# A change to a kernel

A Trainium2 kernel in raw Bass. Each change is traced through the code before it is run; then its result is given, and at the end why.

## The inputs

From the reference program:

~~~python
kernel_name = 'mk_adaln_d1_jaxref_r4_e1a56e'
~~~

The reference program's inputs, by name, type and shape:

~~~text
L0_attn_x: float32 [4, 2048, 256]
L0_attn_w_qkv: float32 [256, 768]
L0_attn_w_proj: float32 [256, 256]
L0_attn_b_proj: float32 [256]
L0_ffn_gate_w: float32 [8, 256]
L0_ffn_w_gate: float32 [8, 256, 352]
L0_ffn_w_up: float32 [8, 256, 352]
L0_ffn_w_down: float32 [8, 352, 256]
L0_ffn_sw_gate: float32 [256, 704]
L0_ffn_sw_up: float32 [256, 704]
L0_ffn_sw_down: float32 [704, 256]
L0_c: float32 [4, 256]
L0_wmod: float32 [256, 1536]
~~~

## The kernel

This version passes the check below. Parts that the changes do not touch are left out, as marked.

~~~python
from contextlib import ExitStack
import numpy as np
import concourse.bass as bass
from concourse import mybir
F32 = mybir.dt.float32
BF16 = mybir.dt.bfloat16
U32 = mybir.dt.uint32
ALU = mybir.AluOpType
ACT = mybir.ActivationFunctionType
AX = mybir.AxisListType
ds = bass.ds
P = 128
B, S, D = 4, 2048, 256
DC = D // P
H, HD = 16, 16
HALF = HD // 2
ST = 512
TPS = ST // P
SPB = S // ST
# ... lines 20 to 29 left out
SCALE = HD ** -0.5
# ... lines 31 to 38 left out
NST = B * SPB
# ... lines 40 to 42 left out
def rope_tables():
    inv = (np.float32(1.0) / np.float32(10000.0) ** (np.arange(0, HD, 2, dtype=np.float32) / np.float32(HD))).astype(np.float32)
    t = np.arange(S, dtype=np.float32)[:, None] * inv[None, :]
    cos, sin = np.cos(t).astype(np.float32), np.sin(t).astype(np.float32)
    def tiled(a):
        return np.ascontiguousarray(a.reshape(NT, P, HD).transpose(1, 0, 2))
    return tiled(np.concatenate([cos, cos], 1)), tiled(np.concatenate([-sin, sin], 1))
def block_kernel(nc, x, w_qkv, w_proj, b_proj, gate_w, w_gate, w_up, w_down, sw_gate, sw_up, sw_down,
# ... lines 51 to 63 left out
    qk_dram = nc.dram_tensor("qk_parts", (GROUPS, 2, 3, HG * HD, S), BF16, kind="Internal").ap()
    v_dram = nc.dram_tensor("v_ones", (GROUPS * S, HG * VW), F32, kind="Internal").ap()
    o_dram = nc.dram_tensor("attn_out", (GROUPS * S, HG * HD), F32, kind="Internal").ap()
    x1_dram = nc.dram_tensor("x_mid", (B * S, D), F32, kind="Internal").ap()
    h2_dram = nc.dram_tensor("h2_t", (B * SPB * P, DC * ST), F32, kind="Internal").ap()
    rows_dram = nc.dram_tensor("expert_rows", (E * REGION, D), F32, kind="Internal").ap()
    made_dram = nc.dram_tensor("expert_made", (NB * ST, D), F32, kind="Internal").ap()
    with ExitStack() as whole:
        def keep(name, shape, dt):
            return whole.enter_context(nc.sbuf_tensor(name, shape, dt))
        C = dict(
            ident=keep("ident", [P, P], F32), ident_b=keep("ident_b", [P, P], BF16),
# ... lines 76 to 79 left out
            which=keep("which_all", [P, NST * TOPK, TPS], F32),
            rank=keep("rank_all", [P, NST * TOPK, TPS], F32),
            weight=keep("weight_all", [P, NST * TPS, TOPK], F32),
            count=keep("count", [P, E], F32),
            made_at=keep("made_at", [P, NST * TOPK, TPS], U32),
# ... lines 85 to 93 left out
def setup_stage(nc, C, ident_dram, cond, wmod, gate_w):
    with ExitStack() as ctx:
        def sb(name, shape, dt=F32):
            return ctx.enter_context(nc.sbuf_tensor(name, shape, dt))
        def sem(name):
            return ctx.enter_context(nc.semaphore(name))
# ... lines 100 to 120 left out
        products = sem("su_products")
        ident, ident_b, mod_t = C["ident"], C["ident_b"], C["mod_t"]
# ... lines 123 to 125 left out
        def _(sp):
            sp.dma_start(c_row[:, :], cond).then_inc(loaded, 16)
            sp.dma_start(ident[:, :], ident_dram).then_inc(loaded, 16)
# ... lines 129 to 131 left out
        def _(act):
# ... lines 133 to 135 left out
        def _(v):
            v.wait_ge(exp_done, 1)
            v.tensor_scalar(c_den[:, :], c_exp[:, :], 1.0, None, ALU.add).then_inc(dve, 1)
# ... lines 139 to 142 left out
            v.tensor_copy(ident_b[:, :], ident[:, :])
# ... lines 144 to 149 left out
            v.wait_ge(products, 1)
# ... lines 151 to 153 left out
            v.tensor_scalar(m, m, 1.0, None, ALU.add)
            v.wait_ge(products, 2)
# ... lines 156 to 162 left out
            for b in range(B):
                v.scalar_tensor_tensor(C["ga"][:, b, :], sign[:, b, 0, :], -1.0, mag[:, b, 0, :], ALU.add, ALU.mult)
                for half in range(2):
                    v.scalar_tensor_tensor(C["gb"][:, 2 * b + half, :], sign[:, b, 1, :], -1.0, mag[:, b, 1, :],
                                           ALU.add, ALU.mult)
            v.wait_ge(products, 3)
            v.tensor_copy(C["sb"][:, :, :], ps_g[:, :, 0, :])
            v.tensor_scalar(C["cb"][:, :, :], ps_g[:, :, 1, :], 1.0, None, ALU.add)
        @block.tensor
        def _(pe):
            pe.wait_ge(loaded, 16 * loads)
            pe.wait_ge(dve, 3)
            for c in range(DC):
                pe.transpose(ps_gw[:, c, :], gw_row[:, c * P:(c + 1) * P], ident[0:E, 0:E])
            for c in range(DC):
                last = pe.transpose(ps_t[:, c, :], c_silu[:, c * P:(c + 1) * P], ident[0:B, 0:B])
# ... lines 179 to 184 left out
            last.then_inc(products, 1)
            for pair in ((GA, GB), (SB_, CB)):
# ... lines 187 to 190 left out
                        for c in range(DC):
                            last = pe.matmul(ps_g[:, b, i, :], c_rep[:, c * B + b, :], wmod_sb[:, c, g * D:(g + 1) * D],
                                             start=(c == 0), stop=(c == DC - 1))
                last.then_inc(products, 1)
# ... lines 195 to 201 stand in the diff
        def ps(name, shape, dt=F32):
            return ctx.enter_context(nc.psum_tensor(name, shape, dt))
        def sem(name):
            return ctx.enter_context(nc.semaphore(name))
        ident, mod_t = C["ident"], C["mod_t"]
        cos = sb("cos", [P, NT, HD])
        sin = sb("sin", [P, NT, HD])
        wqkv = sb("wqkv", [P, DC, 3 * D])
        x_in = sb("x_in", [P, 2, TPS, D])
        stats = sb("stats", [P, TPS, 6])
        mv = sb("mv", [P, TPS, 2])
        var = sb("var", [P, TPS])
        rstd = sb("rstd", [P, TPS])
# ... lines 215 to 224 stand in the diff
        ps_qk = ps("ps_qk", [P, 2, QK])
        ps_v = ps("ps_v", [P, 2, QK])
        ps_x = ps("ps_x", [P, 2, QC, P])
        held = sem("p1_held")
# ... lines 229 to 241 left out
        rope_done = sem("p1_rope")
        sum_done = sem("p1_sum")
        turned = sem("p1_turned")
# ... lines 245 to 247 left out
        part3 = sem("p1_part3")
        qk_stored = [sem(f"p1_qk_stored{i}") for i in range(2)]
        v_stored = [sem(f"p1_v_stored{i}") for i in range(2)]
        QK_DMAS, V_DMAS = 2 * QC, GPB
# ... lines 252 to 258 stand in the diff
            def body(b, last_batch):
# ... lines 260 to 266 stand in the diff
                        row = b * (GPB * S) + (hg * S + s * ST)
# ... lines 268 to 274 stand in the diff
                            g = b * GPB + (hc * 2 + half)
                            dst = qk_dram[ds(g, 1), side, :, :, s * ST:(s + 1) * ST]
                            sp.dma_start(dst.rearrange("o n r t -> r (o n) t"),
                                         parts[half * 64:half * 64 + 64, slot, :, c, :]) \
                                .then_inc(qk_stored[slot], 16)
# ... lines 280 to 286 stand in the diff
            with sp.Fori(0, B - 1) as b:
                body(b, False)
            body(B - 1, True)
            for slot in range(2):
                sp.wait_ge(qk_stored[slot], 16 * QK_DMAS * (NST // 2 + 1))
                sp.wait_ge(v_stored[slot], 16 * V_DMAS * (NST // 2 + 1))
        @block.gpsimd
        def _(pool):
            pool.memset(v_out[:, :, :, :, :].rearrange("p a t h w -> p (a t h w)"), 0.0).then_inc(pool_own, 1)
            pool.wait_ge(pool_own, 1)
# ... lines 297 to 304 stand in the diff
                pool.tensor_scalar(var[:, :], mv[:, :, 1], EPS, None, ALU.add).then_inc(pool_own, 1)
                pool.wait_ge(pool_own, u + 3)
# ... lines 307 to 340 stand in the diff
                for t in range(TPS):
                    last = v.bn_stats(stats[:, t, :], x_in[:, slot, t, :])
                last.then_inc(dve_own, 1)
                v.wait_ge(dve_own, u + 1)
                stand_alone(v, held)
                for t in range(TPS):
                    last = v.bn_aggr(mv[:, t, :], stats[:, t, :])
                last.then_inc(stat_done, 1)
            def normalise(u, slot):
                v.wait_ge(rstd_done, u + 1)
                for t in range(TPS):
                    ins = v.tensor_scalar(xn[:, slot, t, :], x_in[:, slot, t, :], mv[:, t, 0:1], rstd[:, t:t + 1],
                                          ALU.subtract, ALU.mult)
                    ins.then_inc(xn_done, 1)
                v.wait_ge(xn_done, (u + 1) * TPS)
                v.sem_inc(x_read, 1)
            def rope(u, t, tile):
                n = u * TPS + t
# ... lines 359 to 366 stand in the diff
                                sin[:, tile, 0:HALF].unsqueeze(1).to_broadcast([P, G, HALF]), ALU.mult)
                v.tensor_tensor(s[:, :, HALF:HD], src[:, :, 0:HALF],
                                sin[:, tile, HALF:HD].unsqueeze(1).to_broadcast([P, G, HALF]), ALU.mult) \
                    .then_inc(rope_done, 1)
            def leave(u, t, slot):
# ... lines 372 to 402 stand in the diff
            act.sem_inc(v_done, 2)
            def modulate(u, slot, b):
                for c in range(DC):
                    act.wait_ge(ht_turned, u * DC + (c + 1))
                    stand_alone(act, held)
                    act.activation(h_t[:, slot, c, :], ps_ht[:, c, :], ACT.Identity,
                                   bias=mod_t[:, M_SA + c, ds(b, 1)], scale=mod_t[:, M_CA + c, ds(b, 1)]) \
                        .then_inc(ht_done, 1)
            def take_v(u, t, slot, turn):
                if t == 0:
                    act.wait_ge(v_stored[slot], turn * (16 * V_DMAS))
                act.wait_ge(qk_done, u * TPS + (t + 1))
                act.activation(v_out[:, slot, t, :, 0:HD],
                               ps_v[:, t % 2, 0:D].rearrange("p (h d) -> p h d", d=HD), ACT.Copy).then_inc(v_done, 1)
# ... lines 417 to 455 stand in the diff
                    for t in range(TPS):
                        if c == 0:
                            pe.wait_ge(xn_done, u * TPS + (t + 1))
                        last = pe.transpose(ps_ht[:, c, t * P:(t + 1) * P], xn[:, slot, t, c * P:(c + 1) * P], ident[:, :])
                    last.then_inc(ht_turned, 1)
            def products(u, t, slot):
# ... lines 462 to 468 stand in the diff
                              start=(c == 0), stop=(c == DC - 1))
                for c in range(DC):
                    last = pe.matmul(ps_v[:, t % 2, 0:D], h_t[:, slot, c, t * P:(t + 1) * P], wqkv[:, c, QK:3 * D],
                                     start=(c == 0), stop=(c == DC - 1))
# ... lines 473 to 501 stand in the diff
    POSITIONS = [(qt, kc) for qt in reversed(range(NQ)) for kc in range(TPS * (qt + 1))]
    NPOS = len(POSITIONS)
    STEPS = 2 * NPOS
    LAST_OF = [u for u, (qt, kc) in enumerate(POSITIONS) if kc == TPS * (qt + 1) - 1]
    LATE = TPS * (NQ - 1)
    PIECES = [(kt, qi, h) for kt in reversed(range(NQ)) for qi in reversed(range(TPS * kt, NT)) for h in range(HG)]
    LATE_END = 1 + max(i for i, (kt, qi, h) in enumerate(PIECES) if qi >= LATE)
    LATE_LAG = 8
    ITEMS = ["turn rest"] + PIECES[:LATE_END + LATE_LAG] + ["turn late"] + PIECES[LATE_END + LATE_LAG:]
    NITEM = len(ITEMS)
    COUNT = ((HG * TPS, LATE, TPS), (HG * LATE, 0, LATE))
# ... lines 513 to 537 stand in the diff
        def ps(name, shape, dt=F32):
            return ctx.enter_context(nc.psum_tensor(name, shape, dt))
        def sem(name):
            return ctx.enter_context(nc.semaphore(name))
        ident, ident_b = C["ident"], C["ident_b"]
# ... lines 543 to 555 left out
        o_out = sb("o_out", [P, 2, TPS * HG, HD])
# ... lines 557 to 563 left out
        qk_in = [[sem(f"p2_in{s}_{r}") for r in range(NQ)] for s in range(2)]
# ... lines 565 to 573 left out
        max_in = [[sem(f"p2_max{s}_{l}") for l in range(2)] for s in range(2)]
# ... lines 575 to 581 left out
        def _(sp):
            def load_region(g, slot, r):
                cols = slice(r * ST, (r + 1) * ST)
                for stack, side, which in ((k_st, 1, KPART), (q_st, 0, QPART)):
                    for i, part in enumerate(which):
                        sp.dma_start(stack[i * HD:(i + 1) * HD, slot, :, cols],
                                     qk_dram[ds(g, 1), side, part, :, cols].rearrange("o (h d) t -> d (o h) t", d=HD)) \
# ... lines 589 to 607 left out
            def body(it, par, loads, maxima):
                g = it * 2 + par
                store_max(g, par, 1)
                for k in range(NQ):
                    if k == 2 and maxima:
                        store_max(g + 1, 1 - par, 0)
                    if loads:
                        sp.wait_ge(scored, g * STEPS + 2 * (LAST_OF[k] + 1))
                        load_region(g + 2, par, NQ - 1 - k)
                    store_o(g, k)
                if loads:
                    sp.wait_ge(pv_done, g * NPOS + (NPOS + PSLOTS))
                    load_v(g + 2, par)
# ... lines 621 to 627 left out
            with sp.Fori(0, GROUPS // 2 - 1) as it:
# ... lines 629 to 635 left out
        def _(pool):
# ... lines 637 to 647 left out
        def _(act):
            act.sem_inc(exp_done, 2)
            act.sem_inc(o_copied, 1)
            def copy_o(g, k):
                act.wait_ge(pv_done, g * NPOS + (LAST_OF[k] + 1 + PSLOTS))
                act.wait_ge(o_turned, g * NQ + (k + 1))
                act.activation(o_t[:, k % 2, :], ps_o[:, :], ACT.Copy).then_inc(o_copied, 1)
            with act.Fori(0, GROUPS) as g:
                for u, (qt, kc) in enumerate(POSITIONS):
                    j = max(0, kc - TPS * qt)
                    for pair in range(2):
                        act.wait_ge(scored, g * STEPS + (2 * u + pair + 1))
                        if pair == 0:
                            act.wait_ge(pv_done, g * NPOS + (u + 1))
# ... lines 662 to 667 left out
        def _(v):
# ... lines 669 to 671 left out
            def piece(gm, what, count):
                kt, qi, h = what
                w = min(ST, (qi + 1) * P - kt * ST)
                dst = piece_late[:, h * TPS + qi - LATE, kt:kt + 1] if qi >= LATE else \
                    piece_rest[:, h * LATE + qi, kt:kt + 1]
# ... lines 677 to 691 left out
            def item(gm, i, base, stored):
                count_slot[0] = (i + 1) % 2
                what = ITEMS[i]
                if what == "turn rest":
# ... lines 696 to 698 left out
                elif what == "turn late":
# ... lines 700 to 706 left out
            def divide(g, k):
                v.wait_ge(o_turned, g * NQ + (k + 1 + 2))
                flat = ps_t[:, :, :].rearrange("p t (h w) -> p (t h) w", w=VW)
                v.reciprocal(o_inv[:, k % 2, :], flat[:, :, HD]).then_inc(inv_own, 1)
                v.wait_ge(inv_own, g * NQ + (k + 1))
                v.wait_ge(o_stored[k % 2], g * (16 * NQ // 2) + 16 * (k // 2 + 1))
                v.tensor_tensor(o_out[:, k % 2, :, :], flat[:, :, 0:HD],
                                o_inv[:, k % 2, :].unsqueeze(2).to_broadcast([P, TPS * HG, HD]), ALU.mult) \
                    .then_inc(o_done, 1)
            def body(it, par, maxima):
                g = it * 2 + par
                base = g * NITEM + (NITEM - 1)
                stored = ((max_in[par][0], (it + 1) * (16 * MAX_DMAS)),
                          (max_in[1 - par][1], (it + 1) * (16 * MAX_DMAS)))
                for u in range(NPOS):
# ... lines 722 to 726 left out
                if maxima:
                    negate(g + 1, 1, base + NITEM)
                divide(g, NQ - 1)
            for i in range(1, NITEM):
                item(0, i, -1, (None, None))
            negate(0, 1, NITEM - 1)
            with v.Fori(0, GROUPS // 2 - 1) as it:
# ... lines 734 to 738 left out
        def _(pe):
# ... lines 740 to 742 left out
            def item(gm, i, base, slot, turn):
                bank = (i + 1) % 2
                what = ITEMS[i]
                pe.wait_ge(m_taken, base + i + 1)
                if isinstance(what, str):
                    l = 1 if what == "turn rest" else 0
                    pe.wait_ge(max_own, (gm - l) * 2 + (l + 1))
                    stand_alone(pe, held)
                    pe.transpose(ps_m[0:COUNT[l][0], bank, 0:P], nmax[l][:, :], ident[:, :]).then_inc(m_done, 1)
                    return
                kt, qi, h = what
                if i == 1 or ITEMS[i - 1][0] != kt:
                    pe.wait_ge(qk_in[slot][kt], turn * (16 * LOADS))
                w = min(ST, (qi + 1) * P - kt * ST)
                diag = kt == qi // TPS
                last = pe.matmul(ps_m[:, bank, 0:w], q_st[0:ROWS, slot, h, qi * P:(qi + 1) * P],
                                 k_st[0:ROWS, slot, h, kt * ST:kt * ST + w], start=True, stop=not diag)
# ... lines 760 to 762 left out
            def scores(g, u, slot, pair):
                qt, kc = POSITIONS[u]
                diag = kc >= TPS * qt
                j = max(0, kc - TPS * qt)
                pe.wait_ge(exp_done, g * STEPS + (2 * u + pair + 1))
                for hh in range(2):
                    h = 2 * pair + hh
                    last = pe.matmul(ps_s[:, pair, hh, j * P:ST],
                                     k_st[0:ROWS + MROWS, slot, h, kc * P:(kc + 1) * P],
                                     q_st[0:ROWS + MROWS, slot, h, qt * ST + j * P:(qt + 1) * ST],
# ... lines 773 to 777 left out
            def values(g, u, slot, pair):
                qt, kc = POSITIONS[u]
                j = max(0, kc - TPS * qt)
                if kc == 0:
                    pe.wait_ge(o_copied, g * NQ + (NQ - 1 - qt + 1))
                pe.wait_ge(exp_done, g * STEPS + (2 * u + pair + 1 + 2))
                for h in (2 * pair, 2 * pair + 1):
                    last = pe.matmul(ps_o[h * VW:(h + 1) * VW, j * P:ST], vs[:, slot, kc, h * VW:(h + 1) * VW],
                                     probs[:, u % PSLOTS, h, j * P:ST], start=(kc == 0),
                                     stop=(kc == TPS * (qt + 1) - 1), skip_group_check=True)
                if pair == 1:
                    last.then_inc(pv_done, 1)
            def turn_o(g, k):
                pe.wait_ge(o_copied, g * NQ + (k + 1 + 1))
                pe.wait_ge(o_done, g * NQ + (k + 1))
                for t in range(TPS):
                    last = pe.transpose(ps_t[:, t, :], o_t[:, k % 2, t * P:(t + 1) * P], ident[:, :])
                last.then_inc(o_turned, 1)
            def body(it, par, maxima):
                g = it * 2 + par
                base = g * NITEM + (NITEM - 1)
                credits = 1 if par else 0
                for u, (qt, kc) in enumerate(POSITIONS):
                    if u == 0:
# ... lines 802 to 817 stand in the diff
                        turn_o(g, LAST_OF.index(u - 2))
                turn_o(g, NQ - 1)
            for i in range(1, NITEM):
                item(0, i, -1, 0, 1)
            pe.wait_ge(max_in[0][0], 16 * MAX_DMAS)
            for pair in range(2):
                scores(0, 0, 0, pair)
            with pe.Fori(0, GROUPS // 2 - 1) as it:
# ... lines 826 to 829 left out
def middle_stage(nc, C, o_dram, x_flat, w_proj, b_proj, iota_dram, x1_dram, h2_dram,
                 rows_dram):
    FIRST, LAST = -4, NST
    RSLOTS = 4
    def steps_of(run, engine):
        def within(u):
            return lambda k: 0 <= u + k < NST
        for u in range(FIRST, SPB):
            run(u // SPB, u % SPB, within(u))
        with engine.Fori(1, B - 1) as b:
            for s in range(SPB):
                run(b, s, lambda k: True)
        for u in range((B - 1) * SPB, LAST + 1):
            run(u // SPB, u % SPB, within(u))
    with ExitStack() as ctx:
        def sb(name, shape, dt=F32):
            return ctx.enter_context(nc.sbuf_tensor(name, shape, dt))
        def ps(name, shape, dt=F32):
            return ctx.enter_context(nc.psum_tensor(name, shape, dt))
        def sem(name):
            return ctx.enter_context(nc.semaphore(name))
        ident, ga, gate_t, sb_row, cb_row = (C[k] for k in ("ident", "ga", "gate_t", "sb", "cb"))
# ... lines 852 to 913 left out
        turned = sem("p3_turned")
# ... lines 915 to 936 left out
        def _(sp):
# ... lines 938 to 940 left out
            def load(u, slot, b, part):
                sp.wait_ge(o_read, u + 1)
                sp.wait_ge(xb_done, u + 1)
                for hg in range(GPB):
                    sp.dma_start(o_in[:, slot, :, hg * HG * HD:(hg + 1) * HG * HD],
                                 o_dram[ds(b * (GPB * S) + (hg * S + part * ST), ST), :]
                                 .rearrange("(t p) d -> p t d", p=P)).then_inc(in_done[slot], 16)
                sp.dma_start(x_in[:, slot, :, :], x_flat[ds(u * ST, ST), :].rearrange("(t p) d -> p t d", p=P)) \
                    .then_inc(in_done[slot], 16)
            def run(b, s, has):
                u = b * SPB + s
                if has(4):
                    load(u + 4, s % 2, b + 1, s)
                if has(2):
                    sp.wait_ge(x1_done, u + 3)
                    sp.dma_start(x1_dram[ds((u + 2) * ST, ST), :].rearrange("(t p) d -> p t d", p=P), x1[:, s % 2, :, :]) \
                        .then_inc(x1_stored[s % 2], 16)
                if has(1):
                    sp.wait_ge(h2_done, u * DC + (2 * DC + 2))
                    sp.dma_start(h2_dram[ds((u + 1) * P, P), :], h2[:, (s + 1) % 2, :, :].rearrange("p c t -> p (c t)")) \
                        .then_inc(h2_stored[(s + 1) % 2], 16)
# ... lines 962 to 964 left out
            steps_of(run, sp)
            for slot in range(2):
                sp.wait_ge(x1_stored[slot], 16 * (NST // 2 + 1))
                sp.wait_ge(h2_stored[slot], 16 * (NST // 2 + 1))
        @block.gpsimd
        def _(pool):
# ... lines 971 to 993 left out
            def run(b, s, has):
                u = b * SPB + s
                slot = s % 2
                turn = b * 2 + (s // 2 + 2)
                if has(2):
                    pool.wait_ge(in_done[slot], turn * (16 * IN_DMAS))
                    stand_alone(pool, held)
                    pool.tensor_tensor(xb[:, slot, :, :], x_in[:, slot, :, :],
                                       bga[:, ds(b + (s + 2) // SPB, 1), :].to_broadcast([P, TPS, D]), ALU.add) \
                        .then_inc(xb_done, 1)
                if has(1):
                    pool.wait_ge(stat_done, u + 2)
                    stand_alone(pool, held)
                    pool.tensor_scalar(var[:, :], mv[:, :, 1], EPS, None, ALU.add).then_inc(pool_own, 1)
                    pool.wait_ge(pool_own, u + 4)
                    pool.tensor_tensor(rstd[:, :], var[:, :], power[:, :], ALU.pow).then_inc(rstd_done, 1)
                if has(2):
                    pool.wait_ge(xb_done, u + 3 + 2)
                    pool.wait_ge(y_done, u + 3 + 1)
                    pool.wait_ge(x1_stored[slot], turn * 16)
# ... lines 1014 to 1020 left out
        def _(act):
            act.sem_inc(ot_done, 2)
            act.sem_inc(h2_done, 2)
            def run(b, s, has):
                u = b * SPB + s
                if has(3):
                    act.wait_ge(ot_read, u + 4)
                    act.wait_ge(o_read, u + 4 + 2)
                    for c in range(DC):
                        act.activation(o_t[:, (s + 1) % 2, c, :], ps_o[:, c, :], ACT.Copy).then_inc(ot_done, 1)
# ... lines 1031 to 1033 left out
                if has(1):
                    act.wait_ge(h2_stored[(s + 1) % 2], b * 32 + (16 * ((s + 1) // 2) + 16))
                    for c in range(DC):
                        act.wait_ge(turned, u * DC + (c + 1 + DC))
                        act.activation(h2[:, (s + 1) % 2, c, :], ps_h[:, c, :], ACT.Copy).then_inc(h2_done, 1)
            steps_of(run, act)
        @block.vector
        def _(v):
# ... lines 1042 to 1061 left out
            def normalise(u, slot, rslot, b):
                v.wait_ge(rstd_done, u + 1)
                for t in range(TPS):
                    last = v.tensor_scalar(xn[:, t, :], x1[:, slot, t, :], mv[:, t, 0:1], rstd[:, t:t + 1],
                                           ALU.subtract, ALU.mult)
                last.then_inc(x1_read, 1)
                v.wait_ge(x1_read, u + 1 + 2)
                v.tensor_tensor(scaled[:, :, :], xn[:, :, :], cb_row[:, ds(b, 1), :].to_broadcast([P, TPS, D]),
                                ALU.mult).then_inc(scale_done, 1)
                v.wait_ge(scale_done, u + 1)
                v.wait_ge(rows_out, u + 1)
                v.tensor_tensor(rows[:, rslot, :, :], scaled[:, :, :], sb_row[:, ds(b, 1), :].to_broadcast([P, TPS, D]),
                                ALU.add).then_inc(rows_done, 1)
# ... lines 1075 to 1101 left out
            def choose(u):
# ... lines 1103 to 1128 left out
                v.tensor_tensor(chosen[:, :, :], hit[:, 0, :, :], hit[:, 1, :, :], ALU.add).then_inc(chosen_done, 1)
                assert n[0] == ROUTE
            def run(b, s, has):
# ... lines 1132 to 1147 left out
        def _(pe):
            pe.sem_inc(o_read, 2)
            pe.sem_inc(ot_read, 1)
            def front(u, slot, turn):
                pe.wait_ge(in_done[slot], turn * (16 * IN_DMAS))
# ... lines 1153 to 1164 left out
            def back(u, slot, rslot):
                pe.wait_ge(rows_done, u + 1)
                pe.wait_ge(h2_done, u * DC + DC)
                for c in range(DC):
                    for t in range(TPS):
                        last = pe.transpose(ps_h[:, c, t * P:(t + 1) * P], rows[:, rslot, t, c * P:(c + 1) * P], ident[:, :])
                    last.then_inc(turned, 1)
# ... lines 1172 to 1186 left out
            def run(b, s, has):
                u = b * SPB + s
                if has(-1):
                    ranks(u - 1)
                if has(3):
                    front(u + 3, (s + 1) % 2, b * 2 + ((s + 3) // 2 + 1))
                if has(1):
                    back(u + 1, (s + 1) % 2, (s + 1) % RSLOTS)
# ... lines 1195 to 1197 left out
def expert_stage(nc, C, rows_dram, made_dram, steps_dram, plan_dram, w_gate, w_up, w_down):
# ... lines 1199 to 1202 left out
    with ExitStack() as ctx:
        def sb(name, shape, dt=F32):
            return ctx.enter_context(nc.sbuf_tensor(name, shape, dt))
        def ps(name, shape, dt=F32):
            return ctx.enter_context(nc.psum_tensor(name, shape, dt))
        def sem(name):
            return ctx.enter_context(nc.semaphore(name))
        ident, count = C["ident"], C["count"]
# ... lines 1211 to 1238 left out
        ps_x = ps("ps_x4", [P, DC, ST])
# ... lines 1240 to 1256 left out
        def _(sp):
# ... lines 1258 to 1268 left out
            def load(j, slot, reused):
# ... lines 1270 to 1285 left out
            def body(it, slots, last):
                for slot in slots:
                    j = it * 2 + slot
                    if not last:
                        load(j + 1, 1 - slot, True)
                    sp.wait_ge(made_done, j + 2)
                    sp.dma_start(made_dram[ds(j * ST, ST), :].rearrange("(t p) d -> p t d", p=P), made[:, slot, :, :]) \
                        .then_inc(made_stored[slot], 16)
# ... lines 1294 to 1301 left out
        def _(pool):
            pool.memset(zeros[:, :, :].rearrange("p t d -> p (t d)"), 0.0).then_inc(zeroed, 1)
        @block.scalar
        def _(act):
            act.sem_inc(silu_done, 2)
            act.sem_inc(xt_done, DC)
            def copy_x(j, slot):
                for c in range(DC):
                    act.wait_ge(x_turned, j * DC + (c + 1 + DC))
                    act.activation(x_t[:, slot, c, :], ps_x[:, c, :], ACT.Copy).then_inc(xt_done, 1)
            def body(it, slots, last):
                for slot in slots:
                    j = it * 2 + slot
                    for i, (f, m) in enumerate(CHUNKS):
                        half = (slot + i) % 2
                        act.wait_ge(gu_done, j * NC + (i + 1))
                        act.wait_ge(hid_done, j * NC + (i + 1))
                        act.activation(act_g[0:m, half, :], ps_g[0:m, half, :], ACT.Silu).then_inc(silu_done, 1)
                        if i == 1 and not last:
                            copy_x(j + 1, 1 - slot)
# ... lines 1322 to 1326 left out
        def _(v):
# ... lines 1328 to 1367 left out
            def body(it, slots):
                for slot in slots:
                    j = it * 2 + slot
                    for i, (f, m) in enumerate(CHUNKS):
                        half = (slot + i) % 2
                        v.wait_ge(silu_done, j * NC + (i + 1 + 2))
                        v.wait_ge(down_done, j * NC + (i + 1))
                        v.tensor_tensor(hid[0:m, i, :], act_g[0:m, half, :], ps_u[0:m, half, :], ALU.mult) \
                            .then_inc(hid_done, 1)
                    v.wait_ge(down_done, j * NC + 2 * NC)
                    v.wait_ge(made_stored[slot], it * 16 + 16)
                    v.tensor_copy(made[:, slot, :, :], ps_d[:, :, :]).then_inc(made_done, 1)
# ... lines 1380 to 1383 left out
        def _(pe):
            pe.sem_inc(x_turned, DC)
            pe.sem_inc(down_done, NC)
            def turn(j, slot, turn_no):
# ... lines 1388 to 1415 left out
            def body(it, slots, last):
                for slot in slots:
                    j = it * 2 + slot
                    for i in range(NC):
                        up(j, i, slot, it + 1)
                        if i > 0:
                            down(j, i - 1, slot)
                        if i == 1 and not last:
                            turn(j + 1, 1 - slot, it + (1 + slot))
                    down(j, NC - 1, slot)
# ... lines 1426 to 1429 left out
def shared_stage(nc, C, h2_dram, x1_dram, made_dram, sw_gate, sw_up, sw_down, out_flat):
# ... lines 1431 to 1435 left out
    with ExitStack() as ctx:
        def sb(name, shape, dt=F32):
            return ctx.enter_context(nc.sbuf_tensor(name, shape, dt))
        def ps(name, shape, dt=F32):
            return ctx.enter_context(nc.psum_tensor(name, shape, dt))
        def sem(name):
            return ctx.enter_context(nc.semaphore(name))
# ... lines 1443 to 1452 left out
        first = sb("first", [P, TPS, D])
# ... lines 1454 to 1483 left out
        def _(sp):
# ... lines 1485 to 1488 left out
            def load(u, slot):
                sp.wait_ge(h2_read, u + 1)
                sp.wait_ge(out_done, u + 1)
                sp.dma_start(h2[:, slot, :, :].rearrange("p c t -> p (c t)"), h2_dram[ds(u * P, P), :]) \
                    .then_inc(in_done[slot], 16)
                sp.dma_start(x1[:, slot, :, :], x1_dram[ds(u * ST, ST), :].rearrange("(t p) d -> p t d", p=P)) \
                    .then_inc(in_done[slot], 16)
            def body(it, last):
                for slot in range(2):
                    u = it * 2 + slot
                    if not (last and slot):
                        load(u + 1, 1 - slot)
                    sp.wait_ge(out_done, u + 1 + 2)
                    sp.dma_start(out_flat[ds(u * ST, ST), :].rearrange("(t p) d -> p t d", p=P), y_out[:, :, :]) \
                        .then_inc(stored, 16)
# ... lines 1504 to 1508 left out
            sp.wait_ge(stored, 16 * (NST + 1))
        @block.gpsimd
        def _(pool):
# ... lines 1512 to 1523 left out
            def body(it, last):
                for slot in range(2):
                    u = it * 2 + slot
                    if not (last and slot):
                        gather(u + 1, 1 - slot)
                    pool.wait_ge(in_done[slot], it * 32 + 32)
                    pool.wait_ge(gated_done, u + 1 + 1)
                    pool.wait_ge(stored, u * 16 + 16)
                    pool.tensor_tensor(y_out[:, :, :], gated[:, :, :], x1[:, slot, :, :], ALU.add).then_inc(out_done, 1)
# ... lines 1533 to 1537 left out
        def _(act):
# ... lines 1539 to 1547 left out
        def _(v):
# ... lines 1549 to 1564 left out
            with v.Fori(0, NST // 2) as it:
# ... lines 1566 to 1570 left out
                for slot in range(2):
# ... lines 1572 to 1582 left out
                    v.tensor_tensor(total[:, :, :], ps_d[:, slot, :, :], mix[:, :, :], ALU.add).then_inc(summed, 1)
# ... lines 1584 to 1588 left out
        def _(pe):
# ... lines 1590 to 1639 left out
~~~

## The check

Each version is built for the chip and then run in the instruction-level simulator with its race detector on. The run must end, and the outputs must be finite and agree with the reference within bounds. A version can fail by a data race, a semaphore race, a deadlock, NaN or inf, wrong values, a read of memory that it has not written, or a refusal by the build. The simulator fills memory that was never written with NaN and refuses most reads of bytes that still belong to an earlier tile.

## Change 1, to the kernel above

~~~diff
--- before.py
+++ after.py
@@ -195,7 +195,22 @@
 def qkv_stage(nc, C, x_flat, w_qkv, cos_dram, sin_dram, qk_dram, v_dram):
     QK = 2 * D
     QC = QK // P
-    NST = B * SPB
+    def steps_of(run, engine):
+        def around(b, s, has):
+            def tile(t, k):
+                back = 1 if t < k else 0
+                v = s - back
+                return (b * SPB + v, (t - k) % TPS, v % 2, b * 2 + (v // 2 + 1)) if has(-back) else None
+            return tile
+        def within(u):
+            return lambda k: 0 <= u + k < NST
+        for u in range(-1, SPB):
+            run(u // SPB, u % SPB, within(u)(1), around(u // SPB, u % SPB, within(u)))
+        with engine.Fori(1, B - 1) as b:
+            for s in range(SPB):
+                run(b, s, True, around(b, s, lambda k: True))
+        for u in range((B - 1) * SPB, NST + 1):
+            run(u // SPB, u % SPB, within(u)(1), around(u // SPB, u % SPB, within(u)))
     with ExitStack() as ctx:
         def sb(name, shape, dt=F32):
             return ctx.enter_context(nc.sbuf_tensor(name, shape, dt))
@@ -215,10 +230,10 @@
         power = sb("power", [P, TPS])
         xn = sb("xn", [P, 2, TPS, D])
         h_t = sb("h_t", [P, 2, DC, ST])
-        rot_c = sb("rot_c", [P, 2, QK])
-        rot_s = sb("rot_s", [P, 2, QK])
-        qk = sb("qk", [P, 2, QK])
-        rest = sb("rest", [P, 2, QC, P])
+        rot_c = sb("rot_c", [P, TPS, QK])
+        rot_s = sb("rot_s", [P, TPS, QK])
+        qk = sb("qk", [P, TPS, QK])
+        rest = sb("rest", [P, TPS, QC, P])
         parts = sb("parts", [P, 2, 3, QC, ST], BF16)
         v_out = sb("v_out", [P, 2, TPS, H, VW])
         ps_ht = ps("ps_ht", [P, DC, ST])
@@ -252,7 +267,7 @@
         block = ctx.enter_context(nc.Block())
         @block.sync
         def _(sp):
-            def load(u, slot, turn):
+            def load(u, slot):
                 sp.wait_ge(x_read, u + 1)
                 sp.dma_start(x_in[:, slot, :, :], x_flat[ds(u * ST, ST), :].rearrange("(t p) d -> p t d", p=P)) \
                     .then_inc(x_loaded[slot], 16)
@@ -260,7 +275,7 @@
                 for s in range(SPB):
                     u = b * SPB + s
                     if not (last_batch and s == SPB - 1):
-                        load(u + 1, (s + 1) % 2, None)
+                        load(u + 1, (s + 1) % 2)
                     slot = s % 2
                     sp.wait_ge(v_done, (u + 1) * TPS + 2)
                     for hg in range(GPB):
@@ -268,7 +283,7 @@
                         sp.dma_start(v_dram[ds(row, ST), :].rearrange("(t p) d -> p t d", p=P),
                                      v_out[:, slot, :, hg * HG:(hg + 1) * HG, :].rearrange("p t h w -> p t (h w)")) \
                             .then_inc(v_stored[slot], 16)
-                    sp.wait_ge(part3, (u + 1) * TPS + 2)
+                    sp.wait_ge(part3, (u + 1) * TPS + TPS)
                     for c in range(QC):
                         side, hc = c // DC, c % DC
                         for half in range(2):
@@ -280,7 +295,7 @@
             for slot in range(2):
                 sp.sem_inc(qk_stored[slot], 16 * QK_DMAS)
                 sp.sem_inc(v_stored[slot], 16 * V_DMAS)
-            load(0, 0, 0)
+            load(0, 0)
             sp.dma_start(wqkv[:, :, :], w_qkv.rearrange("(c p) n -> p c n", p=P)).then_inc(consts, 16)
             sp.dma_start(cos[:, :, :], cos_dram).then_inc(consts, 16)
             sp.dma_start(sin[:, :, :], sin_dram).then_inc(consts, 16)
@@ -297,8 +312,8 @@
             pool.memset(v_out[:, :, :, :, HD:HD + 1].rearrange("p a t h w -> p (a t h) w"), 1.0).then_inc(const_init, 1)
             pool.memset(power[:, :], -0.5).then_inc(pool_own, 1)
             pool.wait_ge(pool_own, 2)
-            pool.sem_inc(sum_done, 2)
-            pool.sem_inc(part3, 2)
+            pool.sem_inc(sum_done, TPS)
+            pool.sem_inc(part3, TPS)
             def rstds(u):
                 pool.wait_ge(stat_done, u + 1)
                 stand_alone(pool, held)
@@ -307,34 +322,27 @@
                 pool.tensor_tensor(rstd[:, :], var[:, :], power[:, :], ALU.pow).then_inc(rstd_done, 1)
             def add(u, t):
                 n = u * TPS + t
-                pool.wait_ge(rope_done, n + 1 + 2)
+                pool.wait_ge(rope_done, n + 1 + TPS)
                 pool.wait_ge(turned, n + 1)
-                pool.tensor_tensor(qk[:, t % 2, :], rot_c[:, t % 2, :], rot_s[:, t % 2, :], ALU.add).then_inc(sum_done, 1)
+                pool.tensor_tensor(qk[:, t, :], rot_c[:, t, :], rot_s[:, t, :], ALU.add).then_inc(sum_done, 1)
             def third(u, t, slot):
                 pool.wait_ge(part2, u * TPS + (t + 1))
-                pool.tensor_tensor(parts[:, slot, 2, :, t * P:(t + 1) * P], rest[:, t % 2, :, :],
+                pool.tensor_tensor(parts[:, slot, 2, :, t * P:(t + 1) * P], rest[:, t, :, :],
                                    parts[:, slot, 1, :, t * P:(t + 1) * P], ALU.subtract).then_inc(part3, 1)
-            def body(b, last_batch):
-                for s in range(SPB):
-                    u = b * SPB + s
-                    add(u, 0)
-                    if not (last_batch and s == SPB - 1):
-                        rstds(u + 1)
-                    add(u, 1)
-                    third(u, 0, s % 2)
-                    add(u, 2)
-                    third(u, 1, s % 2)
-                    add(u, 3)
-                    third(u, 2, s % 2)
-                    third(u, 3, s % 2)
-            rstds(0)
-            with pool.Fori(0, B - 1) as b:
-                body(b, False)
-            body(B - 1, True)
+            def run(b, s, more, tile):
+                for t in range(TPS):
+                    if tile(t, 0):
+                        add(b * SPB + s, t)
+                    if t == 0 and more:
+                        rstds(b * SPB + s + 1)
+                    if tile(t, 3):
+                        u, tt, slot, _ = tile(t, 3)
+                        third(u, tt, slot)
+            steps_of(run, pool)
         @block.vector
         def _(v):
             v.sem_inc(x_read, 2)
-            v.sem_inc(rope_done, 2)
+            v.sem_inc(rope_done, TPS)
             v.sem_inc(rest_done, 2)
             def stat(u, slot, turn):
                 v.wait_ge(x_loaded[slot], turn * 16)
@@ -359,8 +367,8 @@
                 v.wait_ge(qk_done, n + 1)
                 v.wait_ge(sum_done, n + 1)
                 src = ps_qk[:, t % 2, :].rearrange("p (g d) -> p g d", d=HD)
-                c = rot_c[:, t % 2, :].rearrange("p (g d) -> p g d", d=HD)
-                s = rot_s[:, t % 2, :].rearrange("p (g d) -> p g d", d=HD)
+                c = rot_c[:, t, :].rearrange("p (g d) -> p g d", d=HD)
+                s = rot_s[:, t, :].rearrange("p (g d) -> p g d", d=HD)
                 G = QK // HD
                 v.tensor_tensor(c, src, cos[:, tile, :].unsqueeze(1).to_broadcast([P, G, HD]), ALU.mult)
                 v.tensor_tensor(s[:, :, 0:HALF], src[:, :, HALF:HD],
@@ -372,31 +380,21 @@
                 n = u * TPS + t
                 v.wait_ge(part1, n + 1)
                 v.wait_ge(part3, n + 1)
-                v.tensor_tensor(rest[:, t % 2, :, :], ps_x[:, t % 2, :, :],
+                v.tensor_tensor(rest[:, t, :, :], ps_x[:, t % 2, :, :],
                                 parts[:, slot, 0, :, t * P:(t + 1) * P], ALU.subtract).then_inc(rest_done, 1)
-            def body(b, last_batch):
-                for s in range(SPB):
-                    u = b * SPB + s
-                    more = not (last_batch and s == SPB - 1)
-                    turn = b * 2 + ((s + 1) // 2 + 1)
-                    rope(u, 0, s * TPS)
-                    if more:
-                        stat(u + 1, (s + 1) % 2, turn)
-                    rope(u, 1, s * TPS + 1)
-                    leave(u, 0, s % 2)
-                    if more:
-                        normalise(u + 1, (s + 1) % 2)
-                    rope(u, 2, s * TPS + 2)
-                    leave(u, 1, s % 2)
-                    rope(u, 3, s * TPS + 3)
-                    leave(u, 2, s % 2)
-                    leave(u, 3, s % 2)
-            stat(0, 0, 1)
-            normalise(0, 0)
+            def run(b, s, more, tile):
+                for t in range(TPS):
+                    if tile(t, 0):
+                        rope(b * SPB + s, t, s * TPS + t)
+                    if t == 0 and more:
+                        stat(b * SPB + s + 1, (s + 1) % 2, b * 2 + ((s + 1) // 2 + 1))
+                    if tile(t, 3):
+                        u, tt, slot, _ = tile(t, 3)
+                        leave(u, tt, slot)
+                    if t == 1 and more:
+                        normalise(b * SPB + s + 1, (s + 1) % 2)
             v.wait_ge(consts, 16 * 3)
-            with v.Fori(0, B - 1) as b:
-                body(b, False)
-            body(B - 1, True)
+            steps_of(run, v)
         @block.scalar
         def _(act):
             act.sem_inc(ht_done, 2)
@@ -417,39 +415,29 @@
             def first(u, t, slot, turn):
                 if t == 0:
                     act.wait_ge(qk_stored[slot], turn * (16 * QK_DMAS))
-                act.wait_ge(turned, u * TPS + (t + 1 + 2))
+                act.wait_ge(turned, u * TPS + (t + 1 + TPS))
                 act.activation(parts[:, slot, 0, :, t * P:(t + 1) * P], ps_x[:, t % 2, :, :], ACT.Copy) \
                     .then_inc(part1, 1)
             def second(u, t, slot):
                 act.wait_ge(rest_done, u * TPS + (t + 1 + 2))
-                act.activation(parts[:, slot, 1, :, t * P:(t + 1) * P], rest[:, t % 2, :, :], ACT.Copy) \
+                act.activation(parts[:, slot, 1, :, t * P:(t + 1) * P], rest[:, t, :, :], ACT.Copy) \
                     .then_inc(part2, 1)
-            def body(b, last_batch):
-                for s in range(SPB):
-                    u, slot = b * SPB + s, s % 2
-                    turn = b * 2 + (s // 2 + 1)
-                    take_v(u, 0, slot, turn)
-                    take_v(u, 1, slot, turn)
-                    first(u, 0, slot, turn)
-                    second(u, 0, slot)
-                    take_v(u, 2, slot, turn)
-                    first(u, 1, slot, turn)
-                    second(u, 1, slot)
-                    take_v(u, 3, slot, turn)
-                    if not (last_batch and s == SPB - 1):
-                        modulate(u + 1, (s + 1) % 2, b + 1 if s == SPB - 1 else b)
-                    first(u, 2, slot, turn)
-                    second(u, 2, slot)
-                    first(u, 3, slot, turn)
-                    second(u, 3, slot)
-            modulate(0, 0, 0)
+            def run(b, s, more, tile):
+                for t in range(TPS):
+                    if t == 2 and more:
+                        modulate(b * SPB + s + 1, (s + 1) % 2, b + (s + 1) // SPB)
+                    if tile(t, 0):
+                        take_v(b * SPB + s, t, s % 2, b * 2 + (s // 2 + 1))
+                    if tile(t, 2):
+                        first(*tile(t, 2))
+                    if tile(t, 3):
+                        u, tt, slot, _ = tile(t, 3)
+                        second(u, tt, slot)
             act.wait_ge(const_init, 1)
-            with act.Fori(0, B - 1) as b:
-                body(b, False)
-            body(B - 1, True)
+            steps_of(run, act)
         @block.tensor
         def _(pe):
-            pe.sem_inc(turned, 2)
+            pe.sem_inc(turned, TPS)
             def turn_h(u, slot):
                 for c in range(DC):
                     pe.wait_ge(ht_done, u * DC + (c + 1))
@@ -462,7 +450,7 @@
                 n = u * TPS + t
                 if t == 0:
                     pe.wait_ge(ht_done, u * DC + (DC + 2))
-                pe.wait_ge(rope_done, n + 1)
+                pe.wait_ge(rope_done, n + TPS - 1)
                 pe.wait_ge(v_done, n + 1)
                 for c in range(DC):
                     pe.matmul(ps_qk[:, t % 2, :], h_t[:, slot, c, t * P:(t + 1) * P], wqkv[:, c, 0:QK],
@@ -473,29 +461,22 @@
                 last.then_inc(qk_done, 1)
             def turn_qk(u, t):
                 n = u * TPS + t
-                pe.wait_ge(sum_done, n + 1 + 2)
+                pe.wait_ge(sum_done, n + 1 + TPS)
                 pe.wait_ge(rest_done, n + 1)
                 for c in range(QC):
-                    last = pe.transpose(ps_x[:, t % 2, c, :], qk[:, t % 2, c * P:(c + 1) * P], ident[:, :])
+                    last = pe.transpose(ps_x[:, t % 2, c, :], qk[:, t, c * P:(c + 1) * P], ident[:, :])
                 last.then_inc(turned, 1)
-            def body(b, last_batch):
-                for s in range(SPB):
-                    u = b * SPB + s
-                    products(u, 0, s % 2)
-                    products(u, 1, s % 2)
-                    turn_qk(u, 0)
-                    products(u, 2, s % 2)
-                    turn_qk(u, 1)
-                    products(u, 3, s % 2)
-                    if not (last_batch and s == SPB - 1):
-                        turn_h(u + 1, (s + 1) % 2)
-                    turn_qk(u, 2)
-                    turn_qk(u, 3)
-            turn_h(0, 0)
+            def run(b, s, more, tile):
+                for t in range(TPS):
+                    if tile(t, 0):
+                        products(b * SPB + s, t, s % 2)
+                    if tile(t, 2):
+                        u, tt, _, _ = tile(t, 2)
+                        turn_qk(u, tt)
+                    if t == 2 and more:
+                        turn_h(b * SPB + s + 1, (s + 1) % 2)
             pe.wait_ge(consts, 16 * 3)
-            with pe.Fori(0, B - 1) as b:
-                body(b, False)
-            body(B - 1, True)
+            steps_of(run, pe)
 def attention_stage(nc, C, qk_dram, v_dram, o_dram):
     MROWS = 2
     NQ = SPB
@@ -513,25 +494,9 @@
     PSLOTS = 4
     LOADS = 2 * len(QPART)
     MAX_DMAS = MROWS * HG
-    FIXED = P // 2
-    def position_cost(u):
-        qt, kc = POSITIONS[u]
-        return ST - max(0, kc - TPS * qt) * P + FIXED if u else 0
-    def item_cost(i):
-        if isinstance(ITEMS[i], str):
-            return P
-        kt, qi, h = ITEMS[i]
-        return min(ST, (qi + 1) * P - kt * ST) + FIXED
     def items_at(u):
-        def upto(u):
-            done = sum(position_cost(k) for k in range(u + 1)) / sum(position_cost(k) for k in range(NPOS))
-            whole, costs = sum(item_cost(i) for i in range(NITEM)), 0
-            for i in range(NITEM):
-                if costs + item_cost(i) > done * whole + 1e-6:
-                    return i
-                costs += item_cost(i)
-            return NITEM
-        return range(upto(u - 1) if u else 0, upto(u))
+        a, b = (NITEM * (u - 1) // (NPOS - 1), NITEM * u // (NPOS - 1)) if u else (0, 0)
+        return range(a, b)
     with ExitStack() as ctx:
         def sb(name, shape, dt=F32):
             return ctx.enter_context(nc.sbuf_tensor(name, shape, dt))
@@ -802,16 +767,16 @@
                         pe.wait_ge(v_in[par], (it + 1) * (16 * NQ))
                     todo = [i for i in items_at(u) if maxima or i == 0]
                     for step in range(4):
-                        if step % 2 == 1:
-                            values(g, u, par, step // 2)
+                        if step >= 2:
+                            values(g, u, par, step - 2)
                         elif u + 1 < NPOS:
                             if step == 0 and u == LAST_OF[0]:
                                 pe.wait_ge(max_in[par][1], (it + 1 + credits) * (16 * MAX_DMAS))
-                            scores(g, u + 1, par, step // 2)
+                            scores(g, u + 1, par, step)
                         elif maxima:
                             if step == 0:
                                 pe.wait_ge(max_in[1 - par][0], (it + 1 + par) * (16 * MAX_DMAS))
-                            scores(g + 1, 0, 1 - par, step // 2)
+                            scores(g + 1, 0, 1 - par, step)
                         for i in todo[len(todo) * step // 4:len(todo) * (step + 1) // 4]:
                             item(g + 1, i, base, 1 - par, it + (1 + par))
                     if u - 2 in LAST_OF:
~~~

### Trace

Step 1. Hunks in order.
- `steps_of` and `around` are added to `qkv_stage`; the local `NST` goes (the module one is B * SPB = 16).
- `rot_c`, `rot_s`, `qk`, `rest` go from 2 to TPS = 4 slots.
- sync: `load` loses an argument; the `part3` wait becomes `(u + 1) * TPS + TPS`.
- gpsimd: credits of `sum_done` and `part3` become 4; `add` and `third` index by t; the order becomes `run`.
- vector: credit of `rope_done` becomes 4; `rope` and `leave` index by t; new order.
- scalar: `first` waits on `turned` with + TPS; `second` reads slot t; new order.
- tensor: credit of `turned` becomes 4; `products` waits `rope_done` at n + TPS - 1; `turn_qk` waits `sum_done` with + TPS; new order.
- attention: a linear `items_at`; PE does both `scores`, then both `values`.

Step 2. Index arithmetic of `steps_of`. The prologue runs u = -1..3, the loop b = 1..2 covers u = 4..11, and the tail runs 12..16. At u = -1, (b, s) = (-1, 3): `more` is 0 <= 0, true, and every tile is None. `stat` gets u 0, slot 0, turn -2 + (4//2 + 1) = 1, as the old opening call had. `modulate` gets b = -1 + 1 = 0. In the loop at s = 0 with back = 1: v = -1, u = 4b - 1, slot 1, turn 2b + (-1//2 + 1) = 2b, which equals (b-1)*2 + 2. At u = 16 only back = 1 tiles survive, so `tile(0..2, 3)` gives tiles 1, 2, 3 of u 15. Every tile is covered once.

Step 3. Credits. `add` n waits `turned` >= n+1 with 4 given, so turn n-4 is complete: it was the reader of `qk` slot t. `rope` n waits `sum_done` >= n+1, so add n-4 is complete and `rot_c`/`rot_s` slot t is free. `leave` n waits `part3` >= n+1, so third n-4 is complete and `rest` slot t is free; `third` waits on `part2`, so `second` has read it too. The PSUM pairs stay two deep: `products` waits `rope_done` >= n+3 with 4 given, so rope n-2 has left `ps_qk` slot t % 2. `turn_qk` waits `rest_done` >= n+1 with 2 given, so leave n-2 is complete, and `leave` itself waited `part1`. No early reuse comes from these counts.

Step 4. Space: four buffers grow by 2 * 512 * 4 = 4 KiB each, 16 KiB per partition. The printed buffers of this stage come to about 105 KiB with the growth; those in C are partly left out. Nothing printed comes near the limit.

Step 5. Does the later placement of tile work agree with the sync queue, whose order did not change? Its body for u is: `load(u + 1, ...)`, wait `v_done`, store v, `sp.wait_ge(part3, (u + 1) * TPS + TPS)`, store qk, then the next trip's `load(u + 2, ...)`. Thus x block 2 is loaded only after sync passes `part3` >= 8 in trip 0. With 4 credits that needs four thirds: tiles 0..3 of u = 0.

Step 6. Pool by hand.
- u = -1: `rstds(0)`.
- u = 0, t = 0: add(0,0), `rstds(1)`; `tile(0, 3)` is None. t = 1: add(0,1). t = 2: add(0,2). t = 3: add(0,3), then `tile(3, 3)` = (0, 0, 0, 1), third(0,0). `part3` = 5.
- u = 1, t = 0: add(1,0), then `if t == 0 and more: rstds(2)`, and only after it third(0,1).
`rstds(2)` starts with `pool.wait_ge(stat_done, 3)`, which needs `stat(2)`.

Step 7. Vector by hand. At u = 0: rope(0,0), stat(1), rope(0,1), normalise(1), rope(0,2), rope(0,3), leave(0,0). At u = 1, t = 0: rope(1,0), then `stat(2, 0, turn)` with turn = 0*2 + (2//2 + 1) = 2, which begins with `v.wait_ge(x_loaded[0], 32)`. load(0) gave 16; the other 16 belong to load(2), which is the third load.

Step 8. Could load(2) have been issued another way? Before the loop sync has only `load(0, 0)`. Trip u = 0 issues load(1), and trip u = 1 issues load(2). A hidden credit on `x_loaded` is ruled out by turn = 1 for block 0: a credit of 16 would let `stat(0)` read before its data. So load(2) waits for `part3` = 8, `part3` = 8 waits for third(0,1), (0,2) and (0,3), and those stand behind `rstds(2)` on Pool, which waits for `stat(2)`, which waits for load(2). Vector also holds leave(0,1) behind stat(2), so third(0,1) lacks its input as well. The cycle has no exit and does not depend on timing.

Step 9. Was the cycle present before? The old Pool body ended each u with `third(u, 3, ...)` before the next `rstds`, and Vector ended with `leave(u, 3, ...)`. `part3` for u was complete before the next stat was asked for. The reordering creates the cycle; the raised credit matches the raised wait constant and does not help sync.

Step 10. Is that point reached? At u = 0, `stat(1)` needs load(1), issued first in trip 0 once `x_read` >= 1 (credit 2). PE: `products(0,0..1)`; at t = 2 `products(0,2)` waits `rope_done` >= 5, given by rope(0,0); turn_qk(0,0) waits `sum_done` >= 5, given by add(0,0); then `turn_h(1)` needs `xn_done` from normalise(1), which Vector reaches after rope(0,1). Scalar does modulate(1) at t = 2 before take_v(0,2), and PE's products(0,3) needs `v_done` >= 4, given by take_v(0,1). first(0,0) follows, then second(0,0) at t = 3 after leave(0,0). Step 0 therefore completes and the stall falls at step 1.

Step 11. Attention, briefly. `scores(u+1, pair)` waits `exp_done` for position u's same pair, so `ps_s[:, pair]` has been read; Scalar's exp of u+1 waits `pv_done` >= g*NPOS + u + 2 in count, whose credit lines are left out. `items_at` is monotone and ends at NITEM for u = NPOS - 1. Nothing wrong shows, and the stage is never reached.

Step 12. Weighing. Slot counts and indices hold on the printed lines, and no race shows in the trips that run. The certain fault is the circular wait among sync (`part3` >= 8), Pool (`stat_done` >= 3) and Vector (`x_loaded[0]` >= 32), with Pool and Vector at u = 1, met on every schedule in `qkv_stage`. The forecast is a hang.

Verdict before the run: it deadlocks (chance of passing: 3 in 100).

### Result

The version deadlocked.

~~~text
DeadlockException: Deadlock detected!
simulate(): machine quiescent with 21 timeline(s) still parked — deadlock:
  core 0 I-1082: parked on SemWait { wait: SyncWait { sync_type: semaphore, id: 108, ant_name: Some("p1_x_loaded0"), wait_mode: sem_ge_imm, wait_value: Some(32), wait_reg: None }, receive_overhead_ns: 7 }
  core 0 I-16039: parked on SemWait { wait: SyncWait { sync_type: semaphore, id: 127, ant_name: Some("p1_part3"), wait_mode: sem_ge_reg, wait_value: None, wait_reg: Some("SP_tmp_228") }, receive_overhead_ns: 0 }
  core 0 I-1743: parked on SemWait { wait: SyncWait { sync_type: semaphore, id: 125, ant_name: Some("p1_rest"), wait_mode: sem_ge_imm, wait_value: Some(4), wait_reg: None }, receive_overhead_ns: 8 }
[cut]
~~~

## Trying a fix

Step 8 found this cycle. `p1_x_loaded0` at 32 is Vector's `stat(2)`, register-held `p1_part3` is sync's, and `p1_rest` at 4 is PE's `turn_qk(0, 3)`, lacking leave(0,1). The rest is cut. Loads must run one block further ahead, before the `part3` wait.

~~~diff
--- before.py
+++ after.py
@@ -275,6 +275,6 @@
                 for s in range(SPB):
                     u = b * SPB + s
-                    if not (last_batch and s == SPB - 1):
-                        load(u + 1, (s + 1) % 2)
+                    if not (last_batch and s >= SPB - 2):
+                        load(u + 2, s % 2)
                     slot = s % 2
                     sp.wait_ge(v_done, (u + 1) * TPS + 2)
@@ -297,4 +297,5 @@
                 sp.sem_inc(v_stored[slot], 16 * V_DMAS)
             load(0, 0)
+            load(1, 1)
             sp.dma_start(wqkv[:, :, :], w_qkv.rearrange("(c p) n -> p c n", p=P)).then_inc(consts, 16)
             sp.dma_start(cos[:, :, :], cos_dram).then_inc(consts, 16)
~~~

Trip u now issues load(u + 2) before waiting for its thirds. Its `x_read` >= u + 3 needs normalise(u), which Vector runs in step u - 1, so each slot is free before reuse. The two opening loads use the credit of 2, and blocks 0 to 15 load once. No buffer grows. The remaining orders trace without a cycle; the left-out attention lines, never reached in the run of change 1, are the main risk. Chance of passing: 88 in 100.

The patched version passed the check.

The run passed, so the stall of step 8 is gone and no second fault showed; the attention hunks were run only together with the rest, and the patched version was not run on a chip. The patch cures the cycle and gives up no part of the change. One reading goes too far: "`p1_rest` at 4 is PE's `turn_qk(0, 3)`". Scalar's `second(0, 1)` waits for 4 too, and the message names no engine.

## Why change 1 failed

A load may stand behind a wait only if the work that meets the wait neither queues behind that load's consumer nor depends on it. The rule follows from the in-order queues of sync, Pool and Vector. The old bodies queued `leave` of all four tiles of block u ahead of `stat(u + 2)` on Vector, and `third` of all four ahead of `rstds(u + 2)` on Pool, and that protected the same sync order. A chip would hang too, since no increment can arrive.

The trace in hindsight. The forecast was right, and steps 6 to 8 decided it: recounted, `part3` does stand at 5, `stat_done` is asked for 3, and the opening `turn` is 1. The result bears out step 8: `p1_x_loaded0` had no hidden credit. Step 9 says too much of the old order: `stat(u + 1)` stood ahead of the leaves of block u, and the printed waits do not show `part3` for u complete when Vector asked for `stat(u + 2)`; the order in the queues was enough. Step 10 has a wrong number: `load(1)` waits for `x_read` >= 2, not 1, and the credit of 2 meets it. Step 4 rests partly on the left-out `VW` and the buffers in C, and step 11 on left-out credit lines of `pv_done`. The trace named no second fault; the patched version keeps the four-slot indices and the attention order, and it passed.

To carry over. When a change delays a pipeline's last stages past a later block's first stage, list what a separate DMA queue waits for before it issues that block's load, and check that the wait can be met by work that neither queues behind the load's first consumer nor depends on it.
